# A change to a kernel

A Trainium2 kernel in raw Bass. Each change is traced through the code before it is run; then its result is given, and at the end why.

## The inputs

From the reference program:

~~~python
kernel_name = 'mk_vit_tower_cls_d1_tok_img768_r4_64a31e'
~~~

The reference program's inputs, by name, type and shape:

~~~text
x: float32 [4, 3, 512, 192]
cls_tok: float32 [1, 1, 192]
L0_tok_freq_bands: float32 [6]
L0_tok_W: float32 [192, 6912]
L0_attn_Wq: float32 [192, 64]
L0_attn_Wk: float32 [192, 64]
L0_attn_Wv: float32 [192, 192]
L0_attn_Wf: float32 [192, 64]
L0_attn_bf: float32 [64]
L0_attn_Wo: float32 [192, 192]
L0_attn_gamma: float32 [192]
L0_attn_beta: float32 [192]
L0_ffn_router_w: float32 [192, 8]
L0_ffn_w_gate: float32 [8, 192, 192]
L0_ffn_w_up: float32 [8, 192, 192]
L0_ffn_w_down: float32 [8, 192, 192]
L0_ffn_ws_gate: float32 [192, 768]
L0_ffn_ws_up: float32 [192, 768]
L0_ffn_ws_down: float32 [768, 192]
L0_ffn_sg_w: float32 [192, 1]
L0_ffn_sg_b: float32 [1]
~~~

## The kernel

This version passes the check below. Parts that the changes do not touch are left out, as marked.

~~~python
from contextlib import ExitStack
import numpy as np
import concourse.bass as bass
from concourse import mybir
F32 = mybir.dt.float32
F32R = mybir.dt.float32r
BF16 = mybir.dt.bfloat16
I32 = mybir.dt.int32
ALU = mybir.AluOpType
ACT = mybir.ActivationFunctionType
AX_X = mybir.AxisListType.X
P = 128
B = 4
C3 = 3
T = 512
D = 192
DB = D - P
NF = 6
M = 64
NE = 8
HS = 768
NCS = HS // P
NT = T // P
J = C3 * D
JC = J // P
NG = 2 * JC + 1
SLOTS = 3
CLS = 2
NR = NE + 2
# ... lines 30 to 36 stand in the diff
C_DEST, C_GATE = XD, XD + 1
GROUPS = (1, 2, 4, 5, 5, 5, 7, 5, 5)
# ... lines 39 to 47 left out
TWO_PI = float(np.float32(2.0 * np.pi))
# ... lines 49 to 51 left out
MAX_ODDS = float(np.float32(1e6) - np.float32(1.0))
CLIP = 20.0
FAR = 1e30
TOK = ((0, 1), (2, 3))
DN0, RT, A0, A1, A2 = 3, 4, 5, 6, 7
# ... lines 57 to 64 stand in the diff
                     ("rank", NE), ("o_a", D), ("o_b", D), ("dest", 2 * NBLK), ("iota", NTILE)):
    PACK[name_] = (sum(n for _, n in PACK.values()), cols_)
PACKED = sum(n for _, n in PACK.values())
def build(nc, xT, wT, freqs, cls_tok, packed, wsa, wsb, wds, wea, web, wdea, wdeb, blank, slots, ydram, out):
    with ExitStack() as ctx:
        def sb(name, shape, dt=F32):
            return ctx.enter_context(nc.sbuf_tensor(name, shape, dt))
        def sem(name):
            return ctx.enter_context(nc.semaphore(name))
        with ExitStack() as first:
            w_tok = first.enter_context(nc.sbuf_tensor("w_tok", [P, NG, 2 * 3, D], F32))
            feat = first.enter_context(nc.sbuf_tensor("feat", [P, SLOTS, 6, T], F32))
# ... lines 77 to 104 left out
        f_col = sb("f_col", [P, NF + 3])
# ... lines 106 to 113 left out
        H = sb("H", [P, B, NT, D])
# ... lines 115 to 119 left out
        with nc.sbuf_tensor("r", [P, 7, T], F32) as r:
# ... lines 121 to 132 left out
        h_c = sb("h_c", [CLS, 1, D])
# ... lines 134 to 144 left out
        oh1, oh2 = sb("oh1", [P, NT + 1, NE]), sb("oh2", [P, NT + 1, NE])
        oh12 = sb("oh12", [P, NT + 1, NE], BF16)
# ... lines 147 to 157 left out
        posf = sb("posf", [P, NT + 1, 2])
        posi = sb("posi", [P, 2, NT + 1, 2], I32)
        em_z, em_r, em_w = sb("em_z", [1, NTILE, NE - 1]), sb("em_r", [1, NTILE]), sb("em_w", [1, NTILE])
        emap, emapi = sb("emap", [1, NTILE]), sb("emapi", [1, NTILE], I32)
        ps = ctx.enter_context(nc.psum_tensor("ps", [P, 8, 512], F32))
        R_E, R_PHI, R_S, R_P, R_C, R_QK, R_K = range(7)
# ... lines 164 to 195 stand in the diff
        yscat = [sem(f"yscat{i}") for i in range(NYR)]
        y_in = [sem(f"y_in{b}") for b in range(B)]
        def width(a):
            cls = a == 0
            return (CLS, CLS, 1) if cls else (T, P, NT)
# ... lines 201 to 218 left out
        def ranked(a):
            return NT + 1 if a == 1 else NT
# ... lines 221 to 243 left out
        def _(sp):
            def load_x(b, k):
                sem_ = xc_in[k]
                if k < JC:
                    sp.dma_start(x[:, k, :], xT[b, k * P:(k + 1) * P, :]).then_inc(sem_, 16)
                else:
                    for half in range(2):
                        sp.dma_start(x[half * DB:(half + 1) * DB, k, :], xT[b, JC * P:J, :]).then_inc(sem_, 16)
            def load_wt(k):
                if k < 2 * JC:
                    j0 = (k // 2) * P
                    src = wT[j0:j0 + P, :, :].rearrange("j (c q i) o -> j c q (i o)", c=2, q=2)[:, :, k % 2, :]
                    sp.dma_start(w_tok[:, k, :, :].rearrange("p (c i) o -> p c (i o)", c=2), src).then_inc(wt_in[k], 16)
                else:
# ... lines 258 to 269 stand in the diff
                if k % 2 == 0:
                    load_x(0, x_block(k))
                load_wt(k)
            sp.dma_start(raw_sa[:, :], wsa).then_inc(ws_in, 16)
            sp.dma_start(raw_sb[:, :], wsb).then_inc(ws_in, 16)
            def next_x(a):
                for k in range(JC + 1):
                    sp.wait_ge(r_ready, NG * a + min(2 * k + 2, NG))
                    load_x(a + 1, k)
            next_x(0)
            sp.dma_start(slots, blank).then_inc(blank_in, 16)
            sp.dma_start(w_down[:, :, :].rearrange("p c d -> p (c d)"), wds).then_inc(wds_in, 16)
            next_x(1)
            next_x(2)
            sp.wait_ge(tok_group, NG * B)
            for p in range(EP):
                cut = slice(p * NE // EP, (p + 1) * NE // EP)
                cols = slice(cut.start * 2 * D, cut.stop * 2 * D)
                sp.dma_start(raw_a[:, cut, :].rearrange("p e n -> p (e n)"), wea[:, cols]).then_inc(eraw_in, 16)
                sp.dma_start(raw_b[:, cut, :].rearrange("p e n -> p (e n)"), web[:, cols]).then_inc(eraw_in, 16)
            sp.wait_ge(esplit_done, EP)
            sp.dma_start(wd_ea[:, :, :].rearrange("p e d -> p (e d)"), wdea).then_inc(wde_in, 16)
            sp.dma_start(wd_eb[:, :, :].rearrange("p e d -> p (e d)"), wdeb).then_inc(wde_in, 16)
            sp.wait_ge(scat, scattered(B))
            s = 0
            for g, n in enumerate(GROUPS):
                if s >= NXS:
                    last = s + n - 1 - NXS
                    for i in range(NYR):
                        sp.wait_ge(yscat[i], 16 * (last // NYR + 1))
# ... lines 300 to 302 left out
            for i in range(NYR):
                sp.wait_ge(yscat[i], 16 * len(range(i, NTILE, NYR)))
# ... lines 305 to 309 left out
            for c in range(2):
                lo = c * NTOK + B * T
                sp.dma_start(y_cls[:, c, :], ydram[lo:lo + CLS, :]).then_inc(yc_in, 16)
            def store(b):
                sp.wait_ge(final_ready, b + 1)
                sp.dma_start(out[b, 1:T + 1, :].rearrange("(i p) d -> p i d", p=P), H[:, b, :, :]).then_inc(out_dma, 16)
            for b in range(B - 1):
                store(b)
# ... lines 318 to 325 stand in the diff
            def rounds(a, k):
                q = NG * a + k
                if not (q < SLOTS):
                    pool.wait_ge(tok_group, q - SLOTS + 1)
                if a == 0 and k == 0:
                    pool.wait_ge(f_in, 32)
                pool.wait_ge(xc_in[x_block(k)], x_parts(k) * (a + 1))
                for i in range(3):
# ... lines 334 to 339 stand in the diff
                if a >= 2:
                    pool.wait_ge(scat, scattered(a - 1))
                for a_ in ((0, 1) if a == 1 else (a,)):
                    TP, nt = width(a_)[1:]
                    b0 = NBLK - 1 if a_ == 0 else (a_ - 1) * NT
# ... lines 345 to 349 left out
            def scatter(a, t):
                if t == 0:
                    pool.wait_ge(blank_in, 16)
                    pool.wait_ge(payb_ready, a)
                    pool.wait_ge(gates_ready, a + 1)
                    pool.wait_ge(slots_ready, a)
# ... lines 356 to 378 left out
            for t in range(ranked(B)):
                scatter(B, t)
            for s in range(NTILE):
                y_scatter(s)
        @block.scalar
# ... lines 384 to 389 stand in the diff
                                   scale=TWO_PI).then_inc(sin_ready, 1)
                if 1 in halves:
                    act.activation(feat[:, k % SLOTS, 3:6, :], feat[:, k % SLOTS, 3:6, :], ACT.Sin,
                                   bias=half_pi[:, :], scale=-TWO_PI).then_inc(sin_ready, 1)
            def take_h(b):
                act.wait_ge(tok_group, NG * (b + 1))
# ... lines 396 to 401 left out
            def attn1(a):
                W, TP, nt = width(a)
                act.wait_ge(xpose1, a + 1)
                act.activation(xt_a[:, 0:W], ps[:, A0, 0:W], ACT.Copy).then_inc(xta_ready, 1)
# ... lines 406 to 416 left out
            def odds(a):
                W, TP, nt = width(a)
                act.wait_ge(f_psum, a + 1)
                act.activation(r[:, R_S, 0:W], ps[:, A0, 0:W], ACT.Exp, bias=neg_bf[:, :],
                               scale=-1.0).then_inc(odds_ready, 1)
                act.wait_ge(e_ready, a + 1)
                act.activation(r[:, R_E, 0:W], r[:, R_E, 0:W], ACT.Exp).then_inc(ee_ready, 1)
            def log_odds(a):
                W, TP, nt = width(a)
                act.wait_ge(oddsc_ready, a + 1)
                act.activation(r[:, R_S, 0:W], r[:, R_S, 0:W], ACT.Ln, bias=one[:, :], scale=1.0).then_inc(s_ready, 1)
# ... lines 428 to 443 left out
            def attn3(a):
                act.wait_ge(at_diag, a + 1)
                for j in range(NT - 1):
                    bank, c0 = score_place(j)
                    ins = act.activation(at[:, j, P:T - P * j], ps[:, bank, c0 + P:c0 + T - P * j], ACT.Copy)
                ins.then_inc(at_rest, 1)
            def attn6(a):
                W, TP, nt = width(a)
                act.wait_ge(xpose2, a + 1)
                act.activation(xt_a[:, 0:W], ps[:, A0, 0:W], ACT.Identity, bias=gb_a[:, 1:2],
                               scale=gb_a[:, 0:1]).then_inc(nta_ready, 1)
# ... lines 455 to 462 left out
            def router(a):
                W, TP, nt = width(a)
                act.wait_ge(dz_ready, a + 1)
                act.activation(ez[0:TP, 0:nt, :], dz[0:TP, 0:nt, :], ACT.Exp).then_inc(ez_ready, 1)
            def take_ranks(a):
                bank, c0 = rank_place(a)
                n = ranked(a) + 1
                act.wait_ge(rank_psum, a)
                act.activation(rks[:, 0:n, :].rearrange("p t e -> p (t e)"), ps[:, bank, c0:c0 + n * NE],
                               ACT.Copy).then_inc(rk_ready, 1)
            def silu(q):
                act.wait_ge(g_psum, q + 1)
                if q >= 2:
                    act.wait_ge(hid_ready, q - 1)
                act.activation(s_ring[:, q % 2, :], ps[:, shared_bank(q, 0), :], ACT.Silu).then_inc(silu_ready, 1)
# ... lines 478 to 484 left out
            def expert_hi(p):
                act.wait_ge(eraw_in, 32 * EP)
                cut = slice(p * NE // EP, (p + 1) * NE // EP)
                act.activation(e_hi[:, cut, :].rearrange("p e n -> p (e n)"),
                               raw_a[:, cut, :].rearrange("p e n -> p (e n)"), ACT.Copy)
                act.activation(e_b[:, cut, :].rearrange("p e n -> p (e n)"),
                               raw_b[:, cut, :].rearrange("p e n -> p (e n)"), ACT.Copy).then_inc(esplit_hi, 1)
            def tile_high(s):
# ... lines 493 to 495 left out
                act.activation(xhr[:, s % 2, :], ps[:, XT[s % 2], 0:2 * P], ACT.Copy).then_inc(rxh_ready, 1)
            def tile_silu(s):
                act.wait_ge(rgu_psum, s + 1)
                if s >= 2:
                    act.wait_ge(rhid_ready, s - 1)
                act.activation(sr[:, s % 2, :], ps[:, GU[s % 2], 0:D], ACT.Silu).then_inc(rsilu_ready, 1)
            def tile_hidden_t(s):
# ... lines 503 to 505 left out
                act.activation(htr[:, s % 2, :], ps[:, HT, 0:2 * P], ACT.Copy).then_inc(rhtr_ready, 1)
            def cls_silu(n):
# ... lines 508 to 513 stand in the diff
            sines(0, 1)
            sines(0, 2)
            attn1(0)
            sines(0, 3)
# ... lines 518 to 525 left out
            sines(0, 7)
            attn8(0)
            sines(0, 8)
            sines(1, 0)
            router(0)
# ... lines 531 to 540 stand in the diff
                sines(b, 4)
                take_v(b, 1)
# ... lines 543 to 549 left out
                sines(b, 6)
                sines(b, 7)
                attn6(b)
                sines(b, 8)
                attn8(b)
# ... lines 555 to 564 stand in the diff
                    take_v(B, 0)
                if q == Q_V23:
# ... lines 567 to 574 left out
                if q == Q_X2:
                    attn6(B)
                if q == Q_X3:
                    attn8(B)
                if q == Q_LG:
# ... lines 580 to 587 stand in the diff
                if 1 <= i < NTILE + 1:
# ... lines 589 to 591 left out
            silu(NQB)
# ... lines 593 to 597 left out
        def _(dve):
# ... lines 599 to 629 left out
            def remainders(a, k):
                q = NG * a + k
                s = k % SLOTS
                dve.wait_ge(n_ready, q + 1)
                for i in range(3):
                    fi = f_index(k, i)
# ... lines 636 to 644 stand in the diff
                    dve.wait_ge(cls_in, 16)
                elif 0 in parts:
                    dve.wait_ge(h_ready, a)
                layernorm(residual(a), normed(a), a, 0, TP, nt, xn_ready, parts=parts)
            def attn1(a):
                W, TP, nt = width(a)
                dve.wait_ge(xpose1, a + 1)
                dve.tensor_copy(xt_b[:, 0:W], ps[0:DB, A1, 0:W]).then_inc(xtb_ready, 1)
# ... lines 653 to 656 left out
            def clip_odds(a):
# ... lines 658 to 661 left out
                dve.scalar_tensor_tensor(r[:, R_PHI, 0:W], ps[:, A2, 0:W], 0.0, r[:, R_E, 0:W],
                                         ALU.max, ALU.add).then_inc(phi_ready, 1)
            def running_sum(a):
                W, TP, nt = width(a)
                dve.wait_ge(s_ready, a + 1)
                dve.tensor_tensor_scan(r[:, R_C, 0:W], one[:, 0:1].to_broadcast([P, W]), r[:, R_S, 0:W],
                                       0.0 if a == 0 else s_c[:, 0:1], ALU.mult, ALU.add).then_inc(scan_ready, 1)
# ... lines 669 to 672 left out
            def weigh_qk(a):
# ... lines 674 to 676 left out
                dve.scalar_tensor_tensor(r[:, R_QK, 0:W], r[:, R_PHI, 0:W], qk_scale[:, 0:1], r[:, R_P, 0:W],
                                         ALU.mult, ALU.mult).then_inc(qk_ready, 1)
# ... lines 679 to 683 left out
            def attn3(a):
                W, TP, nt = width(a)
                dve.wait_ge(at_psum, a + 1)
                for j in range(nt):
                    bank, c0 = score_place(j)
# ... lines 689 to 695 left out
            def divide(a):
                W, TP, nt = width(a)
                xn_ = normed(a)
                n = min(2, nt)
                dve.wait_ge(av_psum, a + 1)
                for i in range((nt + 1) // 2):
                    ins = dve.tensor_scalar(den[0:TP, 2 * i:2 * i + n], ps[0:TP, AV_BANK[i], 0:n * (D + 1)].rearrange(
                        "p (t d) -> p t d", d=D + 1)[:, :, D], DEN_EPS, None, ALU.add)
                ins.then_inc(den_ready, 1)
                dve.wait_ge(den_ready, a + 1)
                dve.reciprocal(rden[0:TP, 0:nt], den[0:TP, 0:nt]).then_inc(rden_ready, 1)
                dve.wait_ge(rden_ready, a + 1)
                for i in range(nt):
                    c0 = (i % 2) * (D + 1)
                    ins = dve.tensor_scalar(xn_[0:TP, i, 0:D], ps[0:TP, AV_BANK[i // 2], c0:c0 + D],
                                            rden[0:TP, i:i + 1], None, ALU.mult)
                ins.then_inc(hh_ready, 1)
                dve.wait_ge(hh_ready, a + 1)
            def norm_heads(a, parts=(0, 1, 2)):
                W, TP, nt = width(a)
                layernorm(normed(a), normed(a), a, 1, TP, nt, hn_ready, parts=parts)
            def attn5(a):
                divide(a)
                norm_heads(a)
# ... lines 720 to 724 left out
            def attn7(a, parts=(0, 1, 2)):
                W, TP, nt = width(a)
                h_ = residual(a)
                dve.wait_ge(wo_psum, a + 1)
                n = min(2, nt)
                for i in range((nt + 1) // 2):
                    ins = dve.tensor_tensor(
                        h_[0:TP, 2 * i:2 * i + n, :], h_[0:TP, 2 * i:2 * i + n, :],
                        ps[0:TP, WO_BANK[i], 0:n * D].rearrange("p (t d) -> p t d", d=D), ALU.add)
                ins.then_inc(h2_ready, 1)
                dve.wait_ge(h2_ready, a + 1)
                norm_rest(a, parts)
            def norm_rest(a, parts):
                W, TP, nt = width(a)
                if a >= 3 and 0 in parts:
                    dve.wait_ge(scat, scattered(a - 2))
                layernorm(residual(a), payload(a), a, 2, TP, nt, xn2_ready, twice=True, parts=parts)
            def attn8(a):
# ... lines 743 to 746 left out
                dve.tensor_tensor(xl_b_, ps[:, A1, 0:W], xh_b_.bitcast(F32), ALU.subtract).then_inc(xl_ready, 1)
            def router(a):
                W, TP, nt = width(a)
                step = [0]
                def next_(ins):
                    step[0] += 1
                    ins.then_inc(top_step, 1)
                    dve.wait_ge(top_step, TOPS * a + step[0])
# ... lines 755 to 758 left out
                dve.wait_ge(lg_psum, a + 1)
                next_(dve.tensor_copy(lg[0:TP, 0:nt, :], ps[0:TP, logit_bank(a), 0:16 * nt].rearrange(
                    "p (t n) -> p t n", n=16)[:, :, 0:NE + 1]))
                for row, (src, oh) in enumerate(zip((L, L2), choice(a))):
                    best, at_ = top[0:TP, 2 * row, 0:nt], top[0:TP, 2 * row + 1, 0:nt]
                    next_(dve.tensor_reduce(best, src, AX_X, ALU.max))
                    next_(dve.tensor_tensor(K, src, wide(best), ALU.is_equal))
                    next_(dve.tensor_tensor(K, K, ranks, ALU.mult))
                    next_(dve.tensor_reduce(at_, K, AX_X, ALU.max))
                    next_(dve.tensor_tensor(oh, K, wide(at_), ALU.is_equal))
# ... lines 769 to 774 stand in the diff
            def gates(a):
                W, TP, nt = width(a)
                step = [0]
                def next_(ins):
                    step[0] += 1
                    ins.then_inc(gt_step, 1)
                    dve.wait_ge(gt_step, GSTEPS * a + step[0])
                dve.wait_ge(ez_ready, a + 1)
                e, iz_ = ez[0:TP, 0:nt, :], iz[0:TP, 0:nt, :]
                om_, p2_ = om[0:TP, 0:nt], p2[0:TP, 0:nt]
# ... lines 785 to 793 stand in the diff
                    dve.wait_ge(scat, scattered(a - 1))
                dve.tensor_tensor(payload(a)[:, :, C_GATE], iz_[:, :, 0], om_, ALU.mult)
                dve.tensor_tensor(payload(a, 1)[:, :, C_GATE], p2_, om_, ALU.mult).then_inc(gates_ready, 1)
                assert step[0] == GSTEPS
            def places(a, parts=(0, 1, 2)):
                n = ranked(a)
                step = [(0, 9, 15)[parts[0]]]
                def next_(ins):
                    step[0] += 1
                    ins.then_inc(pos_step, 1)
                    dve.wait_ge(pos_step, PSTEPS * (a - 1) + step[0])
# ... lines 805 to 807 left out
                if 0 in parts:
                    dve.wait_ge(rk_ready, a)
# ... lines 810 to 821 left out
                if 1 in parts:
# ... lines 823 to 833 left out
                    ins.then_inc(slots_ready, 1)
# ... lines 835 to 849 left out
            def hidden(q):
                dve.wait_ge(u_psum, q + 1)
                dve.wait_ge(silu_ready, q + 1)
                if q >= 3:
                    dve.wait_ge(down_ready, q - 2)
                dve.tensor_tensor(hid_ring[:, q % 3, :], s_ring[:, q % 2, :], ps[:, shared_bank(q, 1), :],
                                  ALU.mult).then_inc(hid_ready, 1)
            def finish(f):
                dve.wait_ge(down_ready, NCS * (f + 1))
                for t in range(NT):
                    h_ = H[:, f, t, :]
                    ins = dve.scalar_tensor_tensor(h_, ps[:, DN0 + t // 2, (t % 2) * D:(t % 2 + 1) * D],
                                                   alpha[:, f * NT + t:f * NT + t + 1], h_, ALU.mult, ALU.add)
                ins.then_inc(out_ready, 1)
# ... lines 864 to 871 left out
            def expert_lo(p):
                cut = slice(p * NE // EP, (p + 1) * NE // EP)
                dve.wait_ge(esplit_hi, p + 1)
                dve.tensor_tensor(e_lo[:, cut, :].rearrange("p e n -> p (e n)"),
                                  raw_a[:, cut, :].rearrange("p e n -> p (e n)"),
                                  e_hi[:, cut, :].rearrange("p e n -> p (e n)").bitcast(F32), ALU.subtract)
                low = e_b[DB:P, cut, :].rearrange("p e n -> p (e n)")
                dve.tensor_tensor(low, raw_b[DB:P, cut, :].rearrange("p e n -> p (e n)"), low.bitcast(F32),
                                  ALU.subtract).then_inc(esplit_done, 1)
# ... lines 881 to 898 left out
            def cls_hidden(n):
                dve.wait_ge(siluc_ready, n + 1)
                u = ps[0:CLS, CLS_UP[n], :].rearrange("p (j h m) -> p j h m", j=2, h=2)
                dve.tensor_tensor(hid_cls[:, n, :, :], s_cls[:, n, :, :], u[:, :, 1, :], ALU.mult).then_inc(hidc_ready, 1)
            def cls_hidden_t():
                dve.wait_ge(htc_psum, 1)
                dve.tensor_copy(ht_cls[:, :], ps[:, CLS_UP[0], 0:NCS * CLS]).then_inc(htc_ready, 1)
            def cls_shared():
                dve.wait_ge(downc_ready, 1)
                dve.scalar_tensor_tensor(h_c[:, 0, :], ps[0:CLS, CLS_UP[1], 0:D], alphas(0)[:, 0:1], h_c[:, 0, :],
                                         ALU.mult, ALU.add).then_inc(sharedc_ready, 1)
# ... lines 910 to 912 left out
            def combine(b):
                dve.wait_ge(y_in[b], 32)
                if b < B - 1:
                    dve.wait_ge(out_ready, b + 1)
                h_ = flat(H[:, b, :, :])
                dve.tensor_tensor(h_, h_, flat(yin[:, 0, b, :, :]), ALU.add).then_inc(done_step, 1)
                dve.wait_ge(done_step, b + 1)
                ins = dve.tensor_tensor(h_, h_, flat(yin[:, 1, b, :, :]), ALU.add)
                if b < B - 1:
                    ins.then_inc(final_ready, 1)
                else:
                    ins.then_inc(done_step, 1)
                    dve.wait_ge(done_step, b + 2)
            def cls_combine():
                dve.wait_ge(yc_in, 32)
                h_ = h_c[:, 0, :]
                dve.tensor_tensor(h_, h_, y_cls[:, 0, :], ALU.add).then_inc(sharedc_ready, 1)
                dve.wait_ge(sharedc_ready, 2)
                dve.tensor_tensor(h_, h_, y_cls[:, 1, :], ALU.add).then_inc(finalc_ready, 1)
# ... lines 932 to 939 left out
                dve.memset(t_[:, :], 0.0)
# ... lines 941 to 947 stand in the diff
            dve.tensor_scalar(neg_bf, neg_bf, -1.0, None, ALU.mult)
            dve.tensor_copy(causal_bf[:, :], causal).then_inc(consts_ok, 1)
            remainders(0, 2)
            attn1(0)
# ... lines 952 to 955 left out
            dve.tensor_tensor(wrb[DB:P, :], wr_raw[DB:P, 1, :], wrb[DB:P, :].bitcast(F32),
                              ALU.subtract).then_inc(router_split, 1)
# ... lines 958 to 971 left out
            remainders(0, 8)
            remainders(1, 0)
            router(0)
            for b in range(1, B):
                remainders(b, 1)
# ... lines 977 to 989 stand in the diff
                running_sum(b)
                weigh_qk(b)
                if b >= 2:
                    places(b - 1, [0])
                remainders(b, 5)
# ... lines 995 to 1001 left out
                if b >= 2:
                    places(b - 1, [2])
                remainders(b, 8)
                attn7(b)
# ... lines 1006 to 1019 stand in the diff
                if q == Q_V23:
# ... lines 1021 to 1052 stand in the diff
                    tile_out(i - 3)
            hidden(NQB)
            for n in range(3):
# ... lines 1056 to 1085 stand in the diff
                                        feat[:, k % SLOTS, i, t * P:(t + 1) * P], w_tok[:, k, i, :],
                                        start=(k == 0 and i == 0 and t % 2 == 0), stop=(k == NG - 1 and i == 5),
                                        skip_group_check=True)
                ins.then_inc(tok_group, 1)
            def attn1(a):
                W, TP, nt = width(a)
                xn_ = normed(a)
                pe.wait_ge(xn_ready, a + 1)
                for i in range(nt):
                    pe.transpose(ps[:, A0, i * P:i * P + TP], xn_[0:TP, i, 0:P], ident[0:TP, 0:TP])
                for i in range(nt):
                    ins = pe.transpose(ps[0:DB, A1, i * P:i * P + TP], xn_[0:TP, i, P:D], ident[0:TP, 0:TP])
                ins.then_inc(xpose1, 1)
# ... lines 1099 to 1122 left out
            def attn3(a):
# ... lines 1124 to 1129 left out
                for j in range(nt):
                    bank, c0 = score_place(j)
# ... lines 1132 to 1134 left out
            def attn5(a):
# ... lines 1136 to 1163 left out
            def attn7(a):
                W, TP, nt = width(a)
                pe.wait_ge(nta_ready, a + 1)
                pe.wait_ge(ntb_ready, a + 1)
                def place(i):
                    return ps[0:TP, WO_BANK[i // 2], (i % 2) * D:(i % 2 + 1) * D]
                for i in range(nt):
                    pe.matmul(place(i), xt_a[:, i * P:i * P + TP], wo_a[:, :], start=(i % 2 == 0), stop=False,
                              skip_group_check=True)
                for i in range(nt):
                    ins = pe.matmul(place(i), xt_b[:, i * P:i * P + TP], wo_b[:, :], start=False, stop=True,
                                    skip_group_check=True)
                ins.then_inc(wo_psum, 1)
# ... lines 1177 to 1185 left out
            def router(a):
                W, TP, nt = width(a)
                xh_a_, xl_a_, xh_b_, xl_b_ = operands(a)
                pe.wait_ge(xh_ready, a + 1)
                pe.wait_ge(xl_ready, a + 1)
                if a >= 1:
                    pe.wait_ge(dz_ready, a)
                for i in range(nt):
                    o, c = ps[0:TP, logit_bank(a), 16 * i:16 * i + NR], slice(i * P, i * P + TP)
                    pe.matmul(o, xh_a_[:, c], wra_hi[:, :], start=True, stop=False)
                    pe.matmul(o, xh_a_[:, c], wra_lo[:, :], start=False, stop=False)
                    pe.matmul(o, xl_a_[:, c], wra_hi[:, :], start=False, stop=False)
                    pe.matmul(o, xh_b_[:, c], wrb[:, :], start=False, stop=False)
                    ins = pe.matmul(o, xl_b_[:, c], wrb[:, :], start=False, stop=True)
                ins.then_inc(lg_psum, 1)
# ... lines 1201 to 1207 stand in the diff
                pe.matmul(ps[:, bank, c0:c0 + n * NE], causal_bf[:, :], oh12[:, 0:n, :].rearrange("p t e -> p (t e)"),
                          start=True, stop=False, skip_group_check=True)
                for d in range(1, n):
                    pe.matmul(ps[:, bank, c0 + d * NE:c0 + n * NE], ones_bf[:, :],
                              oh12[:, 0:n - d, :].rearrange("p t e -> p (t e)"), start=False, stop=(d == n - 1),
# ... lines 1213 to 1216 left out
                ins.then_inc(rank_psum, 1)
# ... lines 1218 to 1223 left out
            def up_one(q, i):
                f, c = q // NCS, q % NCS
                bank = shared_bank(q, i)
                if i == 0 and q >= 2:
                    pe.wait_ge(hid_ready, q - 1)
                if i == 1 and q >= 1:
                    pe.wait_ge(silu_ready, q)
                if q in (1, 2) and bank in TOK[1]:
                    pe.wait_ge(h_ready, B)
                if NQB <= q < NQB + 2:
                    if bank == YB:
                        pe.wait_ge(ry_ready, NTILE)
                    else:
                        pe.wait_ge(rhid_ready, NTILE - (NTILE - 1 - bank) % 2)
                xh_a_, xl_a_, xh_b_, xl_b_ = operands(f + 1)
                product(ps[:, bank, :], c, i, xh_a_, xl_a_, xh_b_, xl_b_).then_inc((g_psum, u_psum)[i], 1)
            def up(q):
                up_one(q, 0)
                up_one(q, 1)
            def down(q):
                f, c = q // NCS, q % NCS
                pe.wait_ge(hid_ready, q + 1)
                if q == 0:
                    pe.wait_ge(h_ready, B)
                    pe.wait_ge(dz_ready, B)
                    pe.wait_ge(wds_in, 16)
                if c == 0 and f >= 1:
                    pe.wait_ge(out_ready, f)
                for t in range(NT):
# ... lines 1253 to 1258 stand in the diff
                    pe.wait_ge(xs_in[group_of(s)], 16)
                if s >= 2:
                    pe.wait_ge(rxl_ready, s - 1)
                pe.transpose(ps[:, XT[s % 2], 0:P], xs[:, s % NXS, 0:P], ident)
                pe.transpose(ps[:, XT[s % 2], P:2 * P], xs[:, s % NXS, P:XD], ident).then_inc(rxt_psum, 1)
            def tile_up(s, e):
                o = ps[:, GU[s % 2], 0:2 * D]
                def of(w):
                    return w[:, bass.ds(e, 1), :].rearrange("p e n -> p (e n)")
                pe.wait_ge(rxh_ready, s + 1)
                pe.wait_ge(rxl_ready, s + 1)
                if s == 0:
                    pe.wait_ge(esplit_done, EP)
                if s >= 2:
                    pe.wait_ge(rhid_ready, s - 1)
                xh, xl = xhr[:, s % 2, :], xlr[:, s % 2, :]
                pe.matmul(o, xh[:, 0:P], of(e_hi), start=True, stop=False)
                pe.matmul(o, xh[:, 0:P], of(e_lo), start=False, stop=False)
# ... lines 1277 to 1279 left out
            def tile_hidden_t(s):
                pe.wait_ge(rhid_ready, s + 1)
# ... lines 1282 to 1286 left out
                pe.transpose(ps[:, HT, P:2 * P], hidt[:, s % 2, P:2 * P], ident).then_inc(rht_psum, 1)
# ... lines 1288 to 1298 left out
            def cls_up():
                pe.wait_ge(rxl_ready, NTILE)
                pe.wait_ge(rhtr_ready, NTILE)
# ... lines 1302 to 1366 left out
            for q in range(NQB):
# ... lines 1368 to 1382 left out
                if q == Q_WO:
                    attn7(B)
                if q == Q_X3:
                    attn8(B)
                if q == Q_LG:
# ... lines 1388 to 1395 stand in the diff
                if i < NTILE:
# ... lines 1397 to 1405 stand in the diff
                    tile_down(i - 3, expert.pop(i - 3))
                if i == NTILE:
                    up_one(NQB, 0)
            up_one(NQB, 1)
            cls_up()
            up(NQB + 1)
# ... lines 1412 to 1422 stand in the diff
    import concourse.bacc as bacc
    from concourse.bass_utils import run_bass_kernel_spmd
# ... lines 1425 to 1485 left out
~~~

## The check

Each version is built for the chip and then run in the instruction-level simulator with its race detector on. The run must end, and the outputs must be finite and agree with the reference within bounds. A version can fail by a data race, a semaphore race, a deadlock, NaN or inf, wrong values, a read of memory that it has not written, or a refusal by the build. The simulator fills memory that was never written with NaN and refuses most reads of bytes that still belong to an earlier tile. The race detector takes semaphore waits and drains, with what follows from them, as order. Queue order serves between TensorE's matmuls and transposes, except in the row-tile case below; on another engine it does not order a compute instruction's write after an earlier compute instruction's read, whatever the distance. It also counts as data races, when nothing orders them, two engines on one PSUM bank and 32-partition quadrant, reads included; two matmuls from different row tiles of one tiling mode into one bank and quadrant; and two Pool instructions in which different Q7 cores both read or both write the same 16 partitions, the cores being counted from each operand's start partition. A wait on an engine's compute instruction covers its earlier compute instructions. Most reads of SBUF or PSUM bytes last written under another tensor's name are refused, padding included.

## Change 1, to the kernel above

~~~diff
--- before.py
+++ after.py
@@ -30,7 +30,7 @@
 NTOK = B * T + CLS
 NBLK = B * NT + 1
 NQ = B * NCS
-NQB = 20
+NQB = 19
 NTILE = (2 * NTOK - NE) // P + NE
 XD = D + DB
 ROW = XD + 2
@@ -57,8 +57,9 @@
 XT, GU, HT, YB = (5, 6), (0, 1), 7, 2
 CLS_UP = (5, 6, 7)
 AV_BANK, WO_BANK = (A2, A1), (A1, A0)
-Q_X1, Q_QKV, Q_V23, Q_RK3, Q_SCORES, Q_AV, Q_X2, Q_WO, Q_X3, Q_LG, Q_RK = 1, 2, 3, 4, 5, 6, 8, 9, 11, 12, 14
-Q_SPLIT = (7, 10, 13, 15)
+Q_X1, Q_QKV, Q_V23, Q_RK3, Q_SCORES, Q_AV, Q_X2, Q_WO, Q_X3, Q_LG, Q_RK = 1, 2, 3, 4, 5, 6, 8, 9, 11, 12, 13
+Q_HI = (5, 8, 11, 13)
+Q_LO = (6, 9, 12, 14)
 PACK = {}
 for name_, cols_ in (("ident", P), ("causal", P), ("qk_a", 2 * M), ("qk_b", 2 * M), ("ff_a", 2 * M), ("ff_b", 2 * M),
                      ("v_a", D), ("v_b", D), ("neg_bf", 1), ("gb_a", 2), ("gb_b", 2), ("wr", 2 * NR), ("sgb", 1),
@@ -164,32 +165,32 @@
         at = r[:, 0:4, :]
         xt_b = r[DB:P, R_K, :]
         names = """w_small f_in ws_in wds_in wde_in cls_in blank_in split_hi split_done router_split consts_ok
-            n_ready r_raw r_ready sin_ready tok_group
+            n_first r_first sin_first wt_first n_ready r_raw r_ready sin_ready tok_group
             h_ready ln_step xn_ready xpose1 xta_ready xtb_ready qk_psum f_psum v01_psum v23_psum v_ready
             e_ready ee_ready odds_ready oddsc_ready s_ready scan_ready c_ready p_ready phi_ready
             qk_ready k_in at_psum at_diag at_rest state_psum state_ready av_psum den_ready rden_ready hh_ready hn_ready
             xpose2 nta_ready ntb_ready wo_psum h2_ready xn2_ready xpose3 xh_ready xl_ready
-            lg_psum top_step dz_ready ez_ready gt_step gates_ready rank_psum rk_ready pos_step slots_ready emap_ready
+            lg_psum top_step dz_ready ez_ready gt_step oh_ready gates_ready rank_psum rk_ready pos_step slots_ready emap_ready
             payb_ready scat
-            g_psum u_psum silu_ready hid_ready down_ready out_ready
+            g_psum u_psum silu_ready hid_ready down_ready down_half out_ready
             eraw_in esplit_hi esplit_done rxt_psum rxh_ready rxl_ready rgu_psum rsilu_ready rhid_ready
             rht_psum rhtr_ready rdn_psum ry_ready hidt_zero
             gc_psum siluc_ready hidc_ready htc_psum htc_ready downc_ready sharedc_ready
-            yc_in done_step final_ready finalc_ready out_dma clsout_dma"""
+            yc_in done_step last_half final_ready finalc_ready out_dma clsout_dma"""
         S = {n: sem(n) for n in names.split()}
         (w_small, f_in, ws_in, wds_in, wde_in, cls_in, blank_in, split_hi, split_done, router_split, consts_ok,
-         n_ready, r_raw, r_ready, sin_ready, tok_group,
+         n_first, r_first, sin_first, wt_first, n_ready, r_raw, r_ready, sin_ready, tok_group,
          h_ready, ln_step, xn_ready, xpose1, xta_ready, xtb_ready, qk_psum, f_psum, v01_psum, v23_psum, v_ready,
          e_ready, ee_ready, odds_ready, oddsc_ready, s_ready, scan_ready, c_ready, p_ready, phi_ready,
          qk_ready, k_in, at_psum, at_diag, at_rest, state_psum, state_ready, av_psum, den_ready, rden_ready, hh_ready, hn_ready,
          xpose2, nta_ready, ntb_ready, wo_psum, h2_ready, xn2_ready, xpose3, xh_ready, xl_ready,
-         lg_psum, top_step, dz_ready, ez_ready, gt_step, gates_ready, rank_psum, rk_ready, pos_step, slots_ready, emap_ready,
+         lg_psum, top_step, dz_ready, ez_ready, gt_step, oh_ready, gates_ready, rank_psum, rk_ready, pos_step, slots_ready, emap_ready,
          payb_ready, scat,
-         g_psum, u_psum, silu_ready, hid_ready, down_ready, out_ready,
+         g_psum, u_psum, silu_ready, hid_ready, down_ready, down_half, out_ready,
          eraw_in, esplit_hi, esplit_done, rxt_psum, rxh_ready, rxl_ready, rgu_psum, rsilu_ready, rhid_ready,
          rht_psum, rhtr_ready, rdn_psum, ry_ready, hidt_zero,
          gc_psum, siluc_ready, hidc_ready, htc_psum, htc_ready, downc_ready, sharedc_ready,
-         yc_in, done_step, final_ready, finalc_ready, out_dma, clsout_dma) = (S[n] for n in names.split())
+         yc_in, done_step, last_half, final_ready, finalc_ready, out_dma, clsout_dma) = (S[n] for n in names.split())
         wt_in = [sem(f"wt_in{k}") for k in range(NG)]
         xc_in = [sem(f"xc_in{k}") for k in range(JC + 1)]
         xs_in = [sem(f"xs_in{g}") for g in range(len(GROUPS))]
@@ -258,12 +259,11 @@
                     for half in range(2):
                         src = wT[JC * P:J, :, :].rearrange("j (c f) o -> j c f o", f=2)[:, :, half, :]
                         sp.dma_start(w_tok[half * DB:(half + 1) * DB, k, :, :], src).then_inc(wt_in[k], 16)
-            for half in range(2):
-                sp.dma_start(f_col[half * DB:(half + 1) * DB, :],
-                             freqs[half:half + 1, :].to_broadcast([DB, NF + 3])).then_inc(f_in, 16)
             load_x(0, 0)
-            load_wt(0)
-            sp.dma_start(h_c[:, 0, :], cls_tok[0:1, :].to_broadcast([CLS, D])).then_inc(cls_in, 16)
+            for c in range(2):
+                src = wT[0:P, :, :].rearrange("j (c q i) o -> j c q (i o)", c=2, q=2)[:, c, 0, :]
+                sp.dma_start(w_tok[:, 0, 3 * c:3 * c + 3, :].rearrange("p i o -> p (i o)"), src).then_inc(
+                    (wt_first, wt_in[0])[c], 16)
             load_wt(1)
             sp.dma_start(pack[:, :], packed).then_inc(w_small, 16)
             for k in range(2, NG):
@@ -318,8 +318,12 @@
             sp.wait_ge(finalc_ready, 1)
             for b in range(B):
                 sp.dma_start(out[b, 0:1, :], h_c[0:1, 0, :]).then_inc(clsout_dma, 16)
-            store(B - 1)
-            sp.wait_ge(out_dma, 16 * B)
+            for half, ready in enumerate((last_half, final_ready)):
+                sp.wait_ge(ready, (1, B)[half])
+                t0 = half * NT // 2
+                sp.dma_start(out[B - 1, 1 + t0 * P:1 + (t0 + NT // 2) * P, :].rearrange("(i p) d -> p i d", p=P),
+                             H[:, B - 1, t0:t0 + NT // 2, :]).then_inc(out_dma, 16)
+            sp.wait_ge(out_dma, 16 * (B + 1))
             sp.wait_ge(clsout_dma, 16 * B)
         @block.gpsimd
         def _(pool):
@@ -334,6 +338,8 @@
                     fi = f_index(k, i)
                     ins = pool.tensor_scalar(feat[:, k % SLOTS, i, :].bitcast(I32), x[:, x_block(k), :],
                                              f_col[:, fi:fi + 1], 1.0, ALU.mult, ALU.mult)
+                    if q == 0 and i < 2:
+                        ins.then_inc(n_first, 1)
                 ins.then_inc(n_ready, 1)
             def second_payload(a):
                 pool.wait_ge(xn2_ready, a + 1)
@@ -384,6 +390,12 @@
         def _(act):
             def sines(a, k, halves=(0, 1)):
                 q = NG * a + k
+                if q == 0:
+                    for i in range(3):
+                        act.wait_ge((r_first, r_ready)[i // 2], (i + 1, 1)[i // 2])
+                        ins = act.activation(feat[:, 0, i, :], feat[:, 0, i, :], ACT.Sin, scale=TWO_PI)
+                        ins.then_inc((sin_first, sin_ready)[i // 2], 1)
+                    halves = (1,)
                 if 0 in halves:
                     act.wait_ge(r_ready, q + 1)
                     act.activation(feat[:, k % SLOTS, 0:3, :], feat[:, k % SLOTS, 0:3, :], ACT.Sin,
@@ -508,6 +520,10 @@
                 act.wait_ge(gc_psum, n + 1)
                 g = ps[0:CLS, CLS_UP[n], :].rearrange("p (j h m) -> p j h m", j=2, h=2)
                 act.activation(s_cls[:, n, :, :], g[:, :, 0, :], ACT.Silu).then_inc(siluc_ready, 1)
+            for half in range(2):
+                act.dma_start(f_col[half * DB:(half + 1) * DB, :],
+                              freqs[half:half + 1, :].to_broadcast([DB, NF + 3])).then_inc(f_in, 16)
+            act.dma_start(h_c[:, 0, :], cls_tok[0:1, :].to_broadcast([CLS, D])).then_inc(cls_in, 16)
             act.wait_ge(consts_ok, 1)
             act.activation(warm[:, :], half_pi[:, :], ACT.Sin)
             sines(0, 0)
@@ -531,10 +547,10 @@
             take_h(0)
             for b in range(1, B):
                 sines(b, 1)
+                sines(b, 2)
+                attn1(b)
                 if b >= 2:
                     router(b - 1)
-                sines(b, 2)
-                attn1(b)
                 sines(b, 3)
                 odds(b)
                 take_v(b, 0)
@@ -555,10 +571,10 @@
                 if b + 1 < B:
                     sines(b + 1, 0)
                 take_h(b)
-            router(B - 1)
             for q in range(NQB):
                 silu(q)
                 if q == Q_X1:
+                    router(B - 1)
                     attn1(B)
                 if q == Q_QKV:
                     odds(B)
@@ -580,8 +596,8 @@
                     router(B)
                 if q == Q_RK:
                     take_ranks(B)
-                if q in Q_SPLIT:
-                    expert_hi(Q_SPLIT.index(q))
+                if q in Q_HI:
+                    expert_hi(Q_HI.index(q))
             for i in range(NTILE + 2):
                 if i < NTILE:
                     tile_high(i)
@@ -636,9 +652,17 @@
                     ins = dve.scalar_tensor_tensor(feat[:, s, i, :], x[:, x_block(k), :], f_col[:, fi:fi + 1],
                                                    feat[:, s, i, :].bitcast(I32), ALU.mult, ALU.subtract)
                 ins.then_inc(r_raw, 1)
-                dve.wait_ge(r_raw, q + 1)
+                dve.wait_ge(r_raw, q + 3)
                 dve.tensor_scalar(feat[:, s, 3:6, :].bitcast(I32), feat[:, s, 0:3, :].bitcast(I32), 0x7FFFFFFF, None,
                                   ALU.bitwise_and).then_inc(r_ready, 1)
+            def first_remainders():
+                for i in range(3):
+                    dve.wait_ge((n_first, n_ready)[i // 2], (i + 1, 1)[i // 2])
+                    dve.scalar_tensor_tensor(feat[:, 0, i, :], x[:, 0, :], f_col[:, i:i + 1],
+                                             feat[:, 0, i, :].bitcast(I32), ALU.mult, ALU.subtract).then_inc(r_raw, 1)
+                    dve.wait_ge(r_raw, i + 1)
+                    dve.tensor_scalar(feat[:, 0, 3 + i, :].bitcast(I32), feat[:, 0, i, :].bitcast(I32), 0x7FFFFFFF,
+                                      None, ALU.bitwise_and).then_inc((r_first, r_ready)[i // 2], 1)
             def attn0(a, parts=(0, 1, 2)):
                 W, TP, nt = width(a)
                 if a == 0:
@@ -769,6 +793,9 @@
                     if row == 0:
                         next_(dve.scalar_tensor_tensor(L2, oh, -FAR, L, ALU.mult, ALU.add))
                 assert step[0] == TOPS
+                if a >= 1:
+                    n = ranked(a)
+                    dve.tensor_tensor(oh12[:, 0:n, :], oh1[:, 0:n, :], oh2[:, 0:n, :], ALU.add).then_inc(oh_ready, 1)
                 dve.tensor_tensor(dz[0:TP, 0:nt, 0], top[0:TP, 2, 0:nt], top[0:TP, 0, 0:nt], ALU.subtract)
                 dve.tensor_scalar(dz[0:TP, 0:nt, 1], lg[0:TP, 0:nt, NE], sgb[0:TP, 0:1], -1.0, ALU.add,
                                   ALU.mult).then_inc(dz_ready, 1)
@@ -785,9 +812,6 @@
                 next_(dve.tensor_scalar(iz_, e, 1.0, None, ALU.add))
                 next_(dve.reciprocal(iz_, iz_))
                 dve.tensor_copy(alphas(a), iz_[:, :, 1])
-                if a >= 1:
-                    n = ranked(a)
-                    dve.tensor_tensor(oh12[:, 0:n, :], oh1[:, 0:n, :], oh2[:, 0:n, :], ALU.add)
                 dve.tensor_tensor(p2_, e[:, :, 0], iz_[:, :, 0], ALU.mult)
                 next_(dve.tensor_scalar(om_, iz_[:, :, 1], -1.0, 1.0, ALU.mult, ALU.add))
                 if a >= 2:
@@ -941,7 +965,7 @@
             dve.memset(ones_bf[:, :], 1.0)
             dve.memset(oh1[:, :, :], 0.0)
             dve.memset(oh2[:, :, :], 0.0)
-            remainders(0, 0)
+            first_remainders()
             remainders(0, 1)
             attn0(0)
             dve.wait_ge(w_small, 16)
@@ -977,13 +1001,13 @@
                 attn0(b)
                 if b == 1:
                     gates(0)
-                else:
-                    router(b - 1)
                 remainders(b, 2)
                 attn1(b)
                 if b >= 2:
+                    router(b - 1)
+                remainders(b, 3)
+                if b >= 2:
                     gates(b - 1)
-                remainders(b, 3)
                 negatives(b)
                 clip_odds(b)
                 remainders(b, 4)
@@ -1006,14 +1030,15 @@
                 if b + 1 < B:
                     remainders(b + 1, 0)
                 attn8(b)
-            attn0(B)
-            router(B - 1)
+            attn0(B, [0, 1])
             for q in range(NQB):
                 hidden(q)
                 if q == 0:
-                    gates(B - 1)
+                    attn0(B, [2])
+                    router(B - 1)
                 if q == Q_X1:
                     attn1(B)
+                    gates(B - 1)
                 if q == Q_QKV:
                     negatives(B)
                     clip_odds(B)
@@ -1021,32 +1046,44 @@
                     running_sum(B)
                     weigh_qk(B)
                 if q == Q_RK3:
-                    places(B - 1, [0, 1])
+                    places(B - 1, [0])
                 if q == Q_SCORES:
                     attn3(B)
+                    places(B - 1, [1])
+                if q == Q_AV:
                     places(B - 1, [2])
+                if q in Q_LO:
+                    expert_lo(Q_LO.index(q))
                 if q == Q_AV:
-                    attn5(B)
+                    divide(B)
+                    norm_heads(B, [0])
+                if q == Q_AV + 1:
+                    norm_heads(B, [1])
+                    norm_heads(B, [2])
                 if q == Q_X2:
                     attn6(B)
+                    finish(0)
                 if q == Q_WO:
-                    attn7(B)
+                    attn7(B, [0])
+                if q == Q_WO + 1:
+                    norm_rest(B, [1])
+                    norm_rest(B, [2])
                 if q == Q_X3:
                     attn8(B)
                 if q == Q_LG:
                     router(B)
+                if q == Q_RK:
                     gates(B)
-                if q == Q_RK:
                     places(B, [0, 1])
+                if q == Q_RK + 1:
                     places(B, [2])
-                if q >= 1 and q % NCS == 0:
-                    finish(q // NCS - 1)
-                if q in Q_SPLIT:
-                    expert_lo(Q_SPLIT.index(q))
+                    finish(1)
             dve.memset(hidt[:, :, D:2 * P], 0.0).then_inc(hidt_zero, 1)
             for i in range(NTILE + 3):
                 if i < NTILE:
                     tile_low(i)
+                if i == 0:
+                    finish(2)
                 if 1 <= i < NTILE + 1:
                     tile_hidden(i - 1)
                 if i >= 3:
@@ -1056,30 +1093,44 @@
                 cls_hidden(n)
             hidden(NQB + 1)
             cls_hidden_t()
+            hidden(NQB + 2)
             combine(0)
-            hidden(NQB + 2)
             cls_shared()
+            hidden(NQB + 3)
             combine(1)
-            hidden(NQB + 3)
             combine(2)
+            hidden(NQB + 4)
+            combine(3)
             cls_combine()
-            combine(3)
-            dve.wait_ge(down_ready, NQ)
             for t in range(NT):
+                if t == 0:
+                    dve.wait_ge(down_half, 1)
+                if t == NT // 2:
+                    dve.wait_ge(down_ready, NQ)
                 h_ = H[:, B - 1, t, :]
                 ins = dve.scalar_tensor_tensor(h_, ps[:, DN0 + t // 2, (t % 2) * D:(t % 2 + 1) * D],
                                                alpha[:, (B - 1) * NT + t:(B - 1) * NT + t + 1], h_, ALU.mult, ALU.add)
+                if t == NT // 2 - 1:
+                    ins.then_inc(last_half, 1)
             ins.then_inc(final_ready, 1)
         @block.tensor
         def _(pe):
             def project(a, k):
                 q = NG * a + k
-                if a == 0:
+                if q == 0:
+                    pe.wait_ge(wt_first, 16)
+                elif a == 0:
                     pe.wait_ge(wt_in[k], x_parts(k))
                 elif a >= 2 and k == 0:
                     pe.wait_ge(h_ready, a - 1)
                 for i in range(6):
-                    if i % 3 == 0:
+                    if q == 0 and i < 2:
+                        pe.wait_ge(sin_first, i + 1)
+                    if q == 0 and i in (2, 3):
+                        pe.wait_ge(sin_ready, i - 1)
+                    if q == 0 and i == 3:
+                        pe.wait_ge(wt_in[0], 16)
+                    if q >= 1 and i % 3 == 0:
                         pe.wait_ge(sin_ready, 2 * q + 1 + i // 3)
                     for t in range(NT):
                         ins = pe.matmul(ps[:, TOK[a % 2][t // 2], (t % 2) * D:(t % 2 + 1) * D],
@@ -1201,7 +1252,7 @@
             def ranks(a):
                 n = ranked(a)
                 bank, c0 = rank_place(a)
-                pe.wait_ge(gates_ready, a + 1)
+                pe.wait_ge(oh_ready, a)
                 if a == B - 1:
                     pe.wait_ge(phi_ready, B + 1)
                 total = ps[:, bank, c0 + n * NE:c0 + (n + 1) * NE]
@@ -1253,6 +1304,8 @@
                     ins = pe.matmul(ps[:, DN0 + t // 2, (t % 2) * D:(t % 2 + 1) * D],
                                     hid_ring[:, q % 3, t * P:(t + 1) * P], w_down[:, c, :],
                                     start=(c == 0 and t % 2 == 0), stop=(c == NCS - 1), skip_group_check=True)
+                    if q == NQ - 1 and t == NT // 2 - 1:
+                        ins.then_inc(down_half, 1)
                 ins.then_inc(down_ready, 1)
             def tile_x(s):
                 if s == sum(GROUPS[0:group_of(s)]):
@@ -1388,8 +1441,8 @@
                     router(B)
                 if q == Q_RK:
                     ranks(B)
-                if q >= 1:
-                    down(q - 1)
+                if q >= 2:
+                    down(q - 2)
             pe.wait_ge(emap_ready, 1)
             expert = {}
             for i in range(NTILE + 3):
@@ -1397,9 +1450,11 @@
                     tile_x(i)
                     expert[i] = pe.value_load(emapi[0:1, i:i + 1], min_val=0, max_val=NE - 1)
                 if i == 0:
-                    down(NQB - 1)
+                    down(NQB - 2)
                 if 1 <= i < NTILE + 1:
                     tile_up(i - 1, expert[i - 1])
+                if i == 1:
+                    down(NQB - 1)
                 if 2 <= i < NTILE + 2:
                     tile_hidden_t(i - 2)
                 if i >= 3:
@@ -1412,11 +1467,13 @@
             down(NQB)
             cls_hidden_t()
             up(NQB + 2)
+            down(NQB + 1)
             cls_down()
-            down(NQB + 1)
             up(NQB + 3)
             down(NQB + 2)
+            up(NQB + 4)
             down(NQB + 3)
+            down(NQB + 4)
 def kernel(x, cls_tok, L0_tok_freq_bands, L0_tok_W, L0_attn_Wq, L0_attn_Wk, L0_attn_Wv, L0_attn_Wf, L0_attn_bf,
            L0_attn_Wo, L0_attn_gamma, L0_attn_beta, L0_ffn_router_w, L0_ffn_w_gate, L0_ffn_w_up, L0_ffn_w_down,
            L0_ffn_ws_gate, L0_ffn_ws_up, L0_ffn_ws_down, L0_ffn_sg_w, L0_ffn_sg_b):
~~~

### Trace

1. The hunks in order.
- NQB 20 → 19; NQ = 24, so the tail holds q = 19..23.
- Q_RK 14 → 13; Q_SPLIT becomes Q_HI (5,8,11,13) on ScalarE and Q_LO (6,9,12,14) on VectorE.
- New semaphores: n_first, r_first, sin_first, wt_first, oh_ready, down_half, last_half.
- SP: w_tok group 0 in two DMAs (wt_first, wt_in[0]); f_col and h_c loads leave SP.
- SP: last store in two halves; out_dma target 16·(B+1).
- Pool: n_first on the first two q = 0 instructions.
- ScalarE: per-row sines at q = 0; f_col and h_c DMAs; router(b-1) after attn1(b); router(B-1) at Q_X1.
- VectorE: first_remainders, r_raw offset +3, oh12 sum moved into router, reordered schedule, tail, split final update.
- TensorE: new q = 0 waits, ranks on oh_ready, down_half, down(q-2), extra tail.

2. First group, counts. r_raw gets 3 from first_remainders, then 1 per q ≥ 1, so it stands at q+3; q = 1 waits 4. sin_ready: row 2 gives 1, half 1 gives 2; q = 1 waits 3 and 4 as before. PE waits sin_ready 1 at i = 2 and 2 at i = 3. wt_in[0] now gets one DMA and is waited at 16. f_in: two DMAs, `wait_ge(f_in, 32)` is the full count. out_dma: 3 + 2 stores = 80 = 16·5. The counts agree.

3. First group, ordering. Does the in-place Sin on row i overwrite a row that VectorE's bitwise_and still reads? r_first i+1 (r_ready 1 for row 2) is raised by that instruction. Half 1 reads rows 3:6 after the earlier r_ready ≥ 1 wait. VectorE reads f_col behind n_first, raised by Pool after f_in. `f_col[:, i:i + 1]` assumes f_index(0, i) = i; f_index is left out. Consecutive Pool instructions all start at partition 0, so each core keeps its own 16 partitions. next_x reloads x block 0 after r_ready 2, later than all three reads.

4. DMAs on the ScalarE queue. The Trainium skill, "DMA: Bandwidth & Descriptors", states that ACT issues HWDGE DMAs like SP; these are plain f32 copies. Each semaphore is waited at its full count, so completion order is not relied on.

5. oh12. It is written in router(a), read by PE ranks(a) after oh_ready ≥ a; increments start at a = 1, so the count is a. Does router(a+1) overwrite it before ranks(a) reads? In the loop, places(b-1,[0]) waits rk_ready b-1, behind rank_psum, before router(b). For a = 4, places(3,[0]) at q = 4 precedes router(4) at q = 12. The read of oh1/oh2 follows the last next_ wait. Column NT for a = 1 comes from router(0) or the memset, earlier and covered.

6. ranks loses `wait_ge(gates_ready, a + 1)`. What went with it: order after ScalarE's router and after gates. ranks reads only oh12 and constants. oh_ready follows VectorE's copy out of logit_bank(a), so that bank read is covered. rank_place is left out; oh_ready still lies after all VectorE PSUM reads preceding router(a). ScalarE's take_ranks waits rank_psum only; rks was read by places(a-1), which precedes router(a) and so oh_ready. Likely closed.

7. down(q-2) against hid_ring. hidden(q) waits down_ready q-2, meaning down(q-3). PE iteration q-1 issues down(q-3), which waits hid_ready q-2. No cycle: hidden(3) needs down(0), issued after up(2). Slots q%3 are guarded by that wait.

8. finish against down(c = 0). down(6) in PE iteration 8 waits out_ready 1; finish(0) at VectorE q = 8 needs down_ready 6, down(5), iteration 7. Before it VectorE runs hidden(8) and attn6(B), needing up(8) and the Q_X2 transposes, which stand above down in iteration 8, as `down(q - 2)` closes the loop body. down(12), iteration 14, waits finish(1) at q = 14, after hidden(14) and places(B,[2]); ranks(B) was in iteration 13. down(18) at tile step i = 1 waits finish(2), placed after tile_low(0), needing down(17) from step i = 0. All are met.

9. Cross waits in the B pass. PE attn1(B) at q = 1 waits xn_ready, from attn0(B,[2]) after hidden(0); up(0) does not need it. down(0) in iteration 2 waits dz_ready 4, from router(3) at q = 0. ScalarE router(3) at q = 1 follows silu(1); gates(3) follows VectorE attn1(B), needing only PE. In the b loop ScalarE router(b-1) needs VectorE router(b-1), after attn1(b); gates(b-1) follows remainders(b,3); sines(b,3) follows ScalarE router, whose dz comes earlier. VectorE norm_heads finishes at q = 7, before PE's Q_X2 = 8; norm_rest at q = 10, before Q_X3 = 11. At q = 13: PE ranks needs oh_ready 4 from q = 12; ScalarE router(B) at 12, take_ranks at 13; gates then places. No cycle.

10. Logit bank held longer. VectorE router(b-1) now reads logit_bank(b-1) after attn1(b), so PE may have gone on to the qkv matmuls of b. logit_bank is left out; down(0) waiting dz_ready B suggests RT = 4 = DN0+1, apart from A0..A2 and TOK. That wait stays.

11. Expert split. expert_hi(0) at ScalarE q = 5 waits eraw_in, issued by SP after tok_group 36, already reached. expert_lo(p) follows one q later. SP's wde loads wait esplit_done EP at q = 14; SP then waits `scat`. Whether e_hi or e_lo alias buffers live until q = 7 is left out; raw_a is loaded after tok_group, so these most plausibly reuse tokenizer space, free by then.

12. Tail banks. up_one's guard `NQB <= q < NQB + 2` moves with NQB to q = 19, 20. shared_bank is left out; the guard handles YB and GU banks 0/1 by bank value, whatever the parity. ScalarE's tail, lines 593 to 597, is unchanged and left out; silu(23) must come from it, and the printed lines cannot show this. A range up to NQ would supply it; the earlier version needed four silus.

13. Tail order. PE: up(21), down(20), cls_down, up(22), down(21), up(23), down(22), down(23). hidden(21) needs down(18); hidden(22) down(19); hidden(23) down(20). cls_shared follows hidden(21) and combine(0); cls_down needs htc_ready, given earlier. combine(0..2) wait out_ready 1..3, already raised. No cycle.

14. Split finish. down_half sits on t = 1 of down(23), covering bank 3; VectorE reads bank 3 for t = 0, 1 while PE writes bank 4. Different banks, so no collision under the Trainium skill, "PSUM — Partial Sum Buffer". t = 2 waits down_ready 24. H[3] follows `wait_ge(done_step, b + 2)`. SP stores tiles 0:2 after last_half and 2:4 after final_ready 4.

15. Weighing. No printed line fails. The riskiest new access is VectorE's read of bank 3 beside PE's writes to bank 4, closed by `dve.wait_ge(down_half, 1)`. Residual risk lies in bank maps and the ScalarE tail that are left out, where a race is the likeliest surprise. The forecast is a pass.

Verdict before the run: it passes the check (chance of passing: 62 in 100).

### Result

The version deadlocked.

~~~text
DeadlockException: Deadlock detected!
simulate(): machine quiescent with 15 timeline(s) still parked — deadlock:
  Core 0: DVE waits for PE, PE waits for DVE.
  Core 0: DVE is stuck at I-3219 (EventSemaphore, just before kernel.py:921): rdn_psum (Sem193) is 37 and must be >= 38. PE I-6834 (Matmult, kernel.py:1350) would add 1, but comes 12 instructions after I-6814, where PE is stuck; 1 more instruction would add to it.
  Core 0: PE is stuck at I-6814 (Matmult, kernel.py:1270): ry_ready (Sem194) is 37 and must be >= 39. DVE I-3220 (TensorScalarPtr, kernel.py:921) would add 1, but comes 1 instruction after I-3219, where DVE is stuck; 1 more instruction would add to it.
  Core 0: SP is stuck at I-144 (EventSemaphore, just before kernel.py:308): yscat1 (Sem234) is 144 and must be >= 160. PL I-643 (DMACopy, kernel.py:370) would add 16, but comes 1 instruction after I-642, where PL is stuck.
  Core 0: ACT is stuck at I-1338 (EventSemaphore, just before kernel.py:518): rht_psum (Sem191) is 38 and must be >= 39. PE I-6822 (Matmult, kernel.py:1340) wou
~~~

## Trying a fix

VectorE has `rdn_psum` 37 and needs 38; PE has `ry_ready` 37 and needs 39, which is NTILE. ACT, whose line is cut, waits for `rht_psum` 39, also PE's. The number 39 matches `pe.wait_ge(ry_ready, NTILE)` in `up_one`, taken when the bank is YB. NQB = 19 makes `up_one(NQB, 0)` such a call. At i = 39 it follows `tile_down(36)`, but `tile_down(37)` and `tile_down(38)` come at i = 40 and 41, so VectorE cannot supply outputs 38 and 39. The left-out `shared_bank` is likely (2q + i) % 3, which fits the reuse waits: (20, 0) had bank 1, (19, 0) has bank 2, (19, 1) bank 0. The half issued early must avoid YB. Swapping the halves supplies that and keeps an early product; undoing NQB would not.

~~~diff
--- before.py
+++ after.py
@@ -1461,6 +1461,6 @@
                     tile_down(i - 3, expert.pop(i - 3))
                 if i == NTILE:
-                    up_one(NQB, 0)
-            up_one(NQB, 1)
+                    up_one(NQB, 1)
+            up_one(NQB, 0)
             cls_up()
             up(NQB + 1)
~~~

The early half likely waits for `rhid_ready` 39, supplied by `tile_hidden(38)` after `tile_up(38)`, both at i = 39. The YB half then follows `tile_down(38)`. `g_psum` and `u_psum` each still get one increment, and `hidden(19)` waits for both operands. Risks are the left-out bank map and ScalarE tail, which must supply `silu(23)`, and a race in the reordered tail that the deadlock hid. A pass is more likely than not. Chance of passing: 80 in 100.

The patched version passed the check.

The run confirms that the swap removes the deadlock and that the ScalarE tail and reordered tail pass the simulator's check; the patched version was not run on a chip. The patch cures the fault. It gives up the early gate product, so `silu(NQB)` must await the half issued after the loop. The body of `shared_bank` is left out, and the bank map was inferred from the printed waits. The remark before the run that undoing NQB would not serve is wrong by that map: NQB = 20 with the old order of the halves, and the tail shortened by one, also issues an early product off YB, but takes back that part of the change. By the same map, the swap suits NQB = 19, while 20 would put the early half on YB.

## Why change 1 failed

The rule comes from the code and the message: a PE wait cannot be met by work that PE issues later.

Before the change, NQB = 20 likely put the early half on a GU bank. Its wait was then `rhid_ready` 38, and `tile_hidden(37)` supplies that inside the loop, from a `tile_up` that PE has already issued. No printed line states the bank of the early half, but that bank depends on the value of NQB.

A chip would hang too (not run): the Trainium skill, "Debugging Trainium Hangs", lists unsatisfiable semaphore waits as a cause.

The trace in hindsight. Step 12 went wrong: "the guard handles YB and GU banks 0/1 by bank value, whatever the parity". It checked that each bank gets a wait, not that the wait can be met where it is issued. No step placed `up_one(NQB, 0)` inside the tile loop, ahead of tile_down(37) and tile_down(38); step 13 began at up(21).

The printed lines show that the YB branch deadlocks at i == NTILE. They also point to the bank. `hid_ready, q - 1` for i = 0 and `silu_ready, q` for i = 1 fit a three-bank rotation in 2q+i, and `q in (1, 2) and bank in TOK[1]` fits bank 2 at 2q+i = 2 and 5. Then 38 % 3 = 2 = YB, so the period is likely three, not a parity.

Step 15's "No printed line fails" therefore does not hold. The ScalarE tail doubted in step 12 was not at fault: the patched version leaves it unchanged and passes.

To carry over. When a constant such as NQB shifts which step of a bank rotation is issued early inside another loop, recompute that step's bank and the wait branch it takes. Then check that the awaited count does not depend on instructions later in the same engine's queue.
